# A change to a kernel

A Trainium2 kernel in Tile for eight cores. Each change is traced through the code before it is run; then its result is given, and at the end why.

## The inputs

From the reference program:

~~~python
kernel_name = 'mk_sandwich_d1_jaxref_r4_68d77b'
~~~

The reference program's inputs, by name, type and shape, before any split over the cores:

~~~text
L0_attn_x: bfloat16 [2, 4096, 256]
L0_attn_W_in: bfloat16 [256, 1024]
L0_attn_conv_w: bfloat16 [512, 1, 4]
L0_attn_conv_b: bfloat16 [512]
L0_attn_W_xproj: bfloat16 [512, 48]
L0_attn_W_dt: bfloat16 [16, 512]
L0_attn_b_dt: bfloat16 [512]
L0_attn_A_log: bfloat16 [512, 16]
L0_attn_D_skip: bfloat16 [512]
L0_attn_W_out: bfloat16 [512, 256]
L0_ffn_router: bfloat16 [256, 8]
L0_ffn_experts_gate: bfloat16 [8, 256, 128]
L0_ffn_experts_up: bfloat16 [8, 256, 128]
L0_ffn_experts_down: bfloat16 [8, 128, 256]
L0_ffn_shared_gate: bfloat16 [256, 256]
L0_ffn_shared_up: bfloat16 [256, 256]
L0_ffn_shared_down: bfloat16 [256, 256]
~~~

## The kernel

This version passes the check below. Lines that stand in the diff are not repeated here, as marked.

~~~python
import numpy as np
import concourse.bass as bass
import concourse.tile as tile
from concourse import mybir
from concourse.masks import make_identity
from concourse.expressions import smax
from contextlib import ExitStack
BF = mybir.dt.bfloat16
F32 = mybir.dt.float32
ALU = mybir.AluOpType
AF = mybir.ActivationFunctionType
NCH = 4
CH = 1024
# ... lines 14 to 20 stand in the diff
        "L0_attn_W_dt": (None, q),
        "L0_attn_b_dt": (q,),
        "L0_attn_A_log": (q, None),
        "L0_attn_D_skip": (q,),
    }
def kernel(tc, ins, outs):
    nc = tc.nc
# ... lines 28 to 67 stand in the diff
            return t16, t32
        cb16, cb32 = load_vec("cb", 4)
        S.dma_start(out=cb16[:], in_=ins["L0_attn_conv_b"].rearrange("(j p) -> p j", p=128))
# ... lines 71 to 94 stand in the diff
                                in_=ins[en][:, k * 128:(k + 1) * 128, :].rearrange("e p f -> p e f"))
# ... lines 96 to 123 stand in the diff
            rs = work.tile([128, n, 1], F32, name=name + "rs", tag="lnrs", bufs=4)
            for i, a in enumerate(src_list):
                V.bn_stats(st[:npart, i, :], a)
                V.bn_aggr(mv[:npart, i, :], st[:npart, i, :])
            if act:
                S.activation(rs[:npart], mv[:npart, :, 1:2], AF.Ln, bias=epst[:npart, 0:1])
                S.activation(rs[:npart], rs[:npart], AF.Exp, scale=-0.5)
            else:
                V.tensor_scalar(mv[:npart, :, 1:2], mv[:npart, :, 1:2], EPS, None, ALU.add)
                G.tensor_tensor(rs[:npart], mv[:npart, :, 1:2], mhalf[:npart, 0:n].unsqueeze(2), ALU.pow)
            if mask is not None:
                V.tensor_tensor(rs[:npart, 0, :], rs[:npart, 0, :], mask, ALU.mult)
            if not nbias:
                return mv, rs
            nb = work.tile([128, n, 1], F32, name=name + "nb", tag="lnnb", bufs=4)
            V.scalar_tensor_tensor(nb[:npart], mv[:npart, :, 0:1], -1.0, rs[:npart], ALU.mult, ALU.mult)
            return nb, rs
        def ln_apply(eng, dst, src, mv, rs, i, npart=128):
            if eng is V:
                eng.tensor_scalar(dst, src, mv[:npart, i, 0:1], rs[:npart, i, 0:1], ALU.subtract, ALU.mult)
            elif eng is S:
# ... lines 145 to 169 stand in the diff
            yield
            tp = psg.tile([128, 2, 2, 128], BF, name="tp", tag="g")
# ... lines 172 to 219 stand in the diff
                sl = slice(hf * 512, hf * 512 + 512)
                dp = psg.tile([128, 512], F32, name="dp", tag="g")
                T.matmul(dp[:], Wdt[:], dts[:, sl], start=True, stop=True)
                if hf == 0:
# ... lines 224 to 277 stand in the diff
            op = psg.tile([128, 2, 256], F32, name="op", tag="g")
            for b in range(2):
                for q in range(4):
                    T.matmul(op[:, b, :], yg_r[c][:, b * 4 + q, :], Wout[:, q, :], start=(q == 0), stop=(q == 3))
            nb, rs = ln_stats([op[:, b, :] for b in range(2)], 2, "l2", act=True, nbias=True)
            yield
            x1 = work.tile([128, 2, 256], F32, name="x1")
            for b in range(2):
                ln_apply(S, x1[:, b, :], op[:, b, :], nb, rs, b)
            G.tensor_tensor(x1[:], x1[:], xt[c][:], ALU.add)
            yield
            nb, rs = ln_stats([x1[:, b, :] for b in range(2)], 2, "l3", act=True, nbias=True)
            xn = work.tile([128, 2, 256], BF, name="xn2", bufs=1)
            for b in range(2):
                ln_apply(G, xn[:, b, :], x1[:, b, :], nb, rs, b)
            yield
            tp = psg.tile([128, 2, 2, 128], BF, name="tp2", tag="g")
            for k in range(2):
                for b in range(2):
                    T.transpose(tp[:, k, b, :], xn[:, b, k * 128:(k + 1) * 128], ident[:])
            xT = work.tile([128, 2, 2, 128], BF, name="xT", bufs=1)
            S.copy(xT[:], tp[:])
            lg = psg.tile([128, 2, 8], F32, name="lg", tag="g")
            for b in range(2):
                for k in range(2):
                    T.matmul(lg[:, b, :], xT[:, k, b, :], Wr[:, k, :], start=(k == 0), stop=(k == 1))
            m8 = work.tile([128, 2, 8], F32, name="m8")
            nm = work.tile([128, 2], F32, name="nm")
            for b in range(2):
                V.max(m8[:, b, :], lg[:, b, :])
            V.tensor_scalar(nm[:].unsqueeze(2), m8[:, :, 0:1], -1.0, None, ALU.mult)
            yield
            ex = work.tile([128, 2, 8], F32, name="ex")
            sm = work.tile([128, 2], F32, name="sm")
            rc = work.tile([128, 2], F32, name="rc")
            co = work.tile([128, 2, 8], F32, name="co")
            for b in range(2):
                S.activation(ex[:, b, :], lg[:, b, :], AF.Exp, bias=nm[:, b:b + 1], accum_out=sm[:, b:b + 1])
            V.reciprocal(rc[:], sm[:])
            for b in range(2):
                V.scalar_tensor_tensor(co[:, b, :], lg[:, b, :], m8[:, b, 1:2], ex[:, b, :], ALU.is_ge, ALU.mult)
                V.tensor_scalar(co[:, b, :], co[:, b, :], rc[:, b:b + 1], None, ALU.mult)
            yield
            sg = []
            for b in range(2):
                sgb = work.tile([128, 1280], BF, name="sg")
                sg.append(sgb)
                for (f0, fn) in FG:
                    gp = psg.tile([128, 512], F32, name="gp", tag="g")
# ... lines 327 to 336 stand in the diff
                    for k in range(2):
                        T.matmul(up[:, 0:fn], xT[:, k, b, :], Wgu[:, 1, k, f0:f0 + fn], start=(k == 0), stop=(k == 1))
                    e0, en = f0 // 128, fn // 128
                    if f0 == 1024:
                        V.tensor_tensor(h[:, 8:10, :].rearrange("p e f -> p (e f)"), sg[b][:, 1024:1280], up[:, 0:256], ALU.mult)
                    elif tail or f0 == 0:
                        for e in range(4):
                            V.scalar_tensor_tensor(h[:, e0 + e, :], sg[b][:, f0 + e * 128:f0 + (e + 1) * 128],
                                                   co[:, b, e0 + e:e0 + e + 1], up[:, e * 128:(e + 1) * 128], ALU.mult, ALU.mult)
                    else:
                        for e in range(4):
                            S.activation(uc[:, e0 + e, :], up[:, e * 128:(e + 1) * 128], AF.Copy,
# ... lines 349 to 449 stand in the diff
            next(pt)
        S.preload_act_table_set("silu_and_others")
        run(pt)
~~~

## The check

Each version is built for the chip and then run in the instruction-level simulator with its race detector on. The run must end, and the outputs must be finite and agree with the reference within bounds. A version can fail by a data race, a semaphore race, a deadlock, NaN or inf, wrong values, a read of memory that it has not written, or a refusal by the build. The simulator fills memory that was never written with NaN and refuses most reads of bytes that still belong to an earlier tile. Tile gives a tile its slot at its first write; tiles of one tag take their slots in the order in which the code first writes them, while other ready work may be reordered; a deadlock over slots is found when the kernel is built. The race detector takes semaphore waits and drains, with what follows from them, as order. Queue order serves between TensorE's matmuls and transposes, except in the row-tile case below; on another engine it does not order a compute instruction's write after an earlier compute instruction's read, whatever the distance. It also counts as data races, when nothing orders them, two engines on one PSUM bank and 32-partition quadrant, reads included; two matmuls from different row tiles of one tiling mode into one bank and quadrant; and two Pool instructions in which different Q7 cores both read or both write the same 16 partitions, the cores being counted from each operand's start partition. A wait on an engine's compute instruction covers its earlier compute instructions. Most reads of SBUF or PSUM bytes last written under another tensor's name are refused, padding included.

## Change 1, to the kernel above

~~~diff
--- before.py
+++ after.py
@@ -14,7 +14,8 @@
 TT = 128
 EPS = 1e-5
 LA = 5
-DAB = 7
+DAB = 8
+ENG = mybir.EngineType
 def input_shard_spec():
     q = ("core_b", "hbm")
     return {
@@ -28,40 +29,48 @@
     V, G, S, T, Y = nc.vector, nc.gpsimd, nc.scalar, nc.tensor, nc.sync
     out = outs[0]
     x = ins["L0_attn_x"]
-    mask_np = np.ones((8, 24, 1), np.float32)
-    mask_np[0, 0:6] = 0.0
+    mask_np = np.ones((8, 48, 1), np.float32)
+    mask_np[0, [0, 1, 2, 24, 25, 26]] = 0.0
     mask_tab = nc.inline_tensor(mask_np, name="halo_mask")
-    xd = [nc.dram_tensor(f"xd{c}", [96, 8, TT], BF) for c in range(NCH)]
+    xd = [nc.dram_tensor(f"xd{c}", [96, 2, 8, 64], BF) for c in range(NCH)]
+    db = nc.dram_tensor("db", [128, 8, 1024], BF)
     od = [nc.dram_tensor(f"od{c}", [8, 128, 512], BF) for c in range(NCH)]
     with ExitStack() as es:
         es.enter_context(nc.allow_non_contiguous_dma(reason="small parameter vectors"))
         es.enter_context(nc.allow_low_precision(reason="bf16 activations"))
-        es.enter_context(tc.manual_schedule(engines={mybir.EngineType.Activation}))
+        es.enter_context(tc.manual_schedule(engines={ENG.Activation, ENG.PE, ENG.DVE, ENG.Pool}))
         const = es.enter_context(tc.sbuf_pool(name="const", bufs=1))
         work = es.enter_context(tc.sbuf_pool(name="work", bufs=2))
         big = es.enter_context(tc.sbuf_pool(name="big", bufs=2))
         psy = es.enter_context(tc.psum_pool(name="psy", bufs=1))
-        psg = es.enter_context(tc.psum_pool(name="psg", bufs=6))
+        psg = es.enter_context(tc.psum_pool(name="psg", bufs=2))
+        psd = es.enter_context(tc.psum_pool(name="psd", bufs=2))
         S.preload_act_table_set("silu_and_others")
         pid = nc.sync.partition_id()
-        uz_r = [const.tile([128, 8, 256], BF, name=f"uzr{c}") for c in range(NCH)]
+        uz2 = [const.tile([128, 8, 256], BF, name=f"uzr{c}") for c in range(2)]
+        dg2 = [const.tile([128, 8, 1024], BF, name=f"dgr{c}") for c in range(2)]
+        uz_r = [uz2[c % 2] for c in range(NCH)]
+        dg_r = [dg2[c % 2] for c in range(NCH)]
         yg_r = [const.tile([128, 8, TT], BF, name=f"ygr{c}") for c in range(NCH)]
         xt = [const.tile([128, 2, 256], BF, name=f"xt{c}") for c in range(NCH)]
-        xh = const.tile([24, 256], BF, name="xh")
-        hmask = const.tile([24, 1], F32, name="hmask")
+        xh = const.tile([48, 256], BF, name="xh")
+        hmask = const.tile([48, 1], F32, name="hmask")
+        xv = x.rearrange("b (c g t) d -> c g t b d", c=NCH, g=2)
         def load_x(c):
-            Y.dma_start(out=xt[c][:], in_=x[:, bass.ds(pid * TT + c * CH, TT), :].rearrange("b t d -> t b d"))
+            for g in range(2):
+                Y.dma_start(out=xt[c][g * 64:(g + 1) * 64], in_=xv[c, g, bass.ds(pid * 64, 64)])
         load_x(0)
-        for c in range(NCH):
-            off = pid * TT + (c * CH - 3)
-            if c == 0:
-                off = smax(off, 0)
-            Y.dma_start(out=xh[c * 6:c * 6 + 6, :], in_=x[:, bass.ds(off, 3), :])
+        for b in range(2):
+            Y.dma_start(out=xh[b * 24:b * 24 + 3, :], in_=x[b, bass.ds(smax(pid * 64 - 3, 0), 3), :])
+            Y.dma_start(out=xh[b * 24 + 3:b * 24 + 24, :],
+                        in_=x[b, 509:509 + 7 * 512, :].rearrange("(k t) d -> k t d", t=512)[:, bass.ds(pid * 64, 3), :])
         Y.dma_start(out=hmask[:], in_=mask_tab[bass.ds(pid, 1), :, :].rearrange("o p f -> (o p) f"))
-        W_in_sb = const.tile([128, 2, 1024], BF, name="W_in_sb")
-        S.dma_start(out=W_in_sb[:], in_=ins["L0_attn_W_in"].rearrange("(k p) c -> p k c", p=128))
+        W_in_sb = work.tile([128, 2, 512], BF, name="W_in_sb", tag="dA", bufs=DAB)
+        S.dma_start(out=W_in_sb[:], in_=ins["L0_attn_W_in"][:, 0:512].rearrange("(k p) c -> p k c", p=128))
         cw = work.tile([128, 512, 4], BF, name="cw", tag="dA", bufs=DAB)
         S.dma_start(out=cw[:], in_=ins["L0_attn_conv_w"].rearrange("c o k -> (o c k)").partition_broadcast(128))
+        Wz = const.tile([128, 2, 512], BF, name="Wz")
+        S.dma_start(out=Wz[:], in_=ins["L0_attn_W_in"][:, 512:1024].rearrange("(k p) c -> p k c", p=128))
         def load_vec(name, n):
             t16 = const.tile([128, n], BF, name=name + "16")
             t32 = const.tile([128, n], F32, name=name + "32")
@@ -71,24 +80,33 @@
         Wx = const.tile([128, 4, 48], BF, name="Wx")
         S.dma_start(out=Wx[:], in_=ins["L0_attn_W_xproj"].rearrange("(j p) r -> p j r", p=128))
         Wdt = const.tile([48, 128], BF, name="Wdt")
-        V.memset(Wdt[:], 0.0)
-        S.dma_start(out=Wdt[0:16, :], in_=ins["L0_attn_W_dt"][:, :])
-        S.dma_start(out=Wdt[32:48, :], in_=ins["L0_attn_W_dt"][:, :])
         bd16, bd32 = load_vec("bd", 1)
-        S.dma_start(out=bd16[:], in_=ins["L0_attn_b_dt"].rearrange("(p o) -> p o", o=1))
         al16 = const.tile([128, 16], BF, name="al16")
-        S.dma_start(out=al16[:], in_=ins["L0_attn_A_log"][:, :])
         ds16, ds32 = load_vec("ds", 1)
-        S.dma_start(out=ds16[:], in_=ins["L0_attn_D_skip"].rearrange("(p o) -> p o", o=1))
-        for c in range(1, NCH):
-            load_x(c)
         Wout = const.tile([128, 4, 256], BF, name="Wout")
         Wr = const.tile([128, 2, 8], BF, name="Wr")
         Wgu = const.tile([128, 2, 2, 1280], BF, name="Wgu")
         Wd = const.tile([128, 10, 256], BF, name="Wd")
+        zt = work.tile([128, 1024], BF, name="zt", tag="dA", bufs=DAB)
+        ident = const.tile([128, 128], BF, name="ident")
+        make_identity(nc, ident[:])
+        V.memset(zt[:], 0.0)
+        V.memset(Wdt[:], 0.0)
+        Y.dma_start(out=db[:], in_=zt[:].unsqueeze(1).to_broadcast([128, 8, 1024]))
+        load_x(1)
+        Y.dma_start(out=Wdt[0:16, :], in_=ins["L0_attn_W_dt"][:, :])
+        Y.dma_start(out=Wdt[32:48, :], in_=ins["L0_attn_W_dt"][:, :])
+        Y.dma_start(out=bd16[:], in_=ins["L0_attn_b_dt"].rearrange("(p o) -> p o", o=1))
+        Y.dma_start(out=al16[:], in_=ins["L0_attn_A_log"][:, :])
+        Y.dma_start(out=ds16[:], in_=ins["L0_attn_D_skip"].rearrange("(p o) -> p o", o=1))
+        warm = psd.tile([128, 2, 512], F32, name="dbu")
+        for i in range(14):
+            T.matmul(warm[:, i % 2, :], ident[:], zt[:, 0:512], start=True, stop=True)
         def load_late():
             Y.dma_start(out=Wout[:], in_=ins["L0_attn_W_out"].rearrange("(j p) m -> p j m", p=128))
             Y.dma_start(out=Wr[:], in_=ins["L0_ffn_router"].rearrange("(k p) e -> p k e", p=128))
+            for c in range(2, NCH):
+                load_x(c)
             for w, (en, sn) in enumerate((("L0_ffn_experts_gate", "L0_ffn_shared_gate"), ("L0_ffn_experts_up", "L0_ffn_shared_up"))):
                 for k in range(2):
                     Y.dma_start(out=Wgu[:, w, k, 0:1024].rearrange("p (e f) -> p e f", e=8),
@@ -96,28 +114,26 @@
                 Y.dma_start(out=Wgu[:, w, :, 1024:1280], in_=ins[sn].rearrange("(k p) f -> p k f", p=128))
             Y.dma_start(out=Wd[:, 0:8, :], in_=ins["L0_ffn_experts_down"].rearrange("e p h -> p e h"))
             Y.dma_start(out=Wd[:, 8:10, :], in_=ins["L0_ffn_shared_down"].rearrange("(k p) h -> p k h", p=128))
-        ident = const.tile([128, 128], BF, name="ident")
-        make_identity(nc, ident[:])
         epst = const.tile([128, 1], F32, name="epst")
         V.memset(epst[:], EPS)
         mhalf = const.tile([128, 2], F32, name="mhalf")
         V.memset(mhalf[:], -0.5)
         W4 = const.tile([128, 4, 2, 512], BF, name="W4")
-        for kt in range(4):
-            for k in range(2):
-                eng = G if kt == 1 else V
-                eng.tensor_tensor(W4[:, kt, k, :], W_in_sb[:, k, 0:512], cw[:, :, kt], ALU.mult)
-        V.tensor_copy(cb32[:], cb16[:])
         Wx96 = const.tile([128, 4, 96], BF, name="Wx96")
         V.memset(Wx96[:], 0.0)
-        V.tensor_copy(Wx96[:, :, 0:32], Wx[:, :, 16:48])
-        V.tensor_copy(Wx96[:, :, 32:48], Wx[:, :, 0:16])
-        V.tensor_copy(Wx96[:, :, 64:80], Wx[:, :, 0:16])
-        V.tensor_copy(bd32[:], bd16[:])
-        V.tensor_copy(ds32[:], ds16[:])
         Aneg = const.tile([128, 16], F32, name="Aneg")
         Ddiag = const.tile([128, 128], BF, name="Ddiag")
-        V.tensor_scalar(Ddiag[:], ident[:], ds32[:, 0:1], None, ALU.mult)
+        def w4(eng, i):
+            eng.tensor_tensor(W4[:, i // 2, i % 2, :], W_in_sb[:, i % 2, 0:512], cw[:, :, i // 2], ALU.mult)
+        def small_consts():
+            V.tensor_copy(cb32[:], cb16[:])
+            V.tensor_copy(Wx96[:, :, 0:16], Wx[:, :, 32:48])
+            V.tensor_copy(Wx96[:, :, 32:48], Wx[:, :, 0:16])
+            V.tensor_copy(Wx96[:, :, 64:80], Wx[:, :, 0:16])
+        def small_consts2():
+            V.tensor_copy(bd32[:], bd16[:])
+            V.tensor_copy(ds32[:], ds16[:])
+            V.tensor_scalar(Ddiag[:], ident[:], ds32[:, 0:1], None, ALU.mult)
         def ln_stats(src_list, n, name, npart=128, mask=None, act=False, nbias=False):
             st = work.tile([128, n, 6], F32, name=name + "st", tag="lnst", bufs=4)
             mv = work.tile([128, n, 2], F32, name=name + "mv", tag="lnmv", bufs=4)
@@ -145,25 +161,31 @@
                 eng.activation(dst, src, AF.Identity, scale=rs[:npart, i, 0:1], bias=mv[:npart, i, 0:1])
             else:
                 eng.tensor_scalar(dst, src, rs[:npart, i, 0:1], mv[:npart, i, 0:1], ALU.mult, ALU.add)
-        haloT = const.tile([128, 2, 24], BF, name="haloT")
+        haloT = const.tile([128, 2, 48], BF, name="haloT")
         def halo():
-            mvh, rsh = ln_stats([xh[:, :]], 1, "h", npart=24, mask=hmask[:, 0:1])
-            xnh = const.tile([24, 256], BF, name="xnh")
-            ln_apply(V, xnh[:], xh[:], mvh, rsh, 0, npart=24)
-            hps = psg.tile([128, 2, 24], BF, name="hps", tag="g")
+            mvh, rsh = ln_stats([xh[:, :]], 1, "h", npart=48, mask=hmask[:, 0:1])
+            w4(V, 4)
+            xnh = const.tile([48, 256], BF, name="xnh")
+            ln_apply(V, xnh[:], xh[:], mvh, rsh, 0, npart=48)
+            hps = psg.tile([128, 2, 48], BF, name="hps", tag="g")
             for k in range(2):
-                T.transpose(hps[:, k, :], xnh[:, k * 128:(k + 1) * 128], ident[0:24, 0:24])
+                T.transpose(hps[:, k, :], xnh[:, k * 128:(k + 1) * 128], ident[0:48, 0:48])
             V.tensor_copy(haloT[:], hps[:])
         cc = es.enter_context(tc.collective(
             replica_groups=[list(range(8))],
-            shared_outs=[t[:] for t in uz_r] + [t[:] for t in yg_r] + [t[:] for t in xd] + [t[:] for t in od],
-            sems=4 * NCH))
-        def send(c, i, dst, src, acq, **kw):
-            inc = cc.remote_dma_broadcast_einops(dst, src, remote_sem=cc.sems[4 * c + i], **kw)
-            cc.wait_inc(cc.sems[4 * c + i], inc, acquire=[acq])
+            shared_outs=[t[:] for t in uz2] + [t[:] for t in dg2] + [t[:] for t in yg_r] + [t[:] for t in xd] + [t[:] for t in od],
+            sems=5 * NCH))
+        def send(c, i, dst, src, **kw):
+            return c, i, dst, cc.remote_dma_broadcast_einops(dst, src, remote_sem=cc.sems[5 * c + i], **kw)
+        def recv(tok, **kw):
+            c, i, dst, inc = tok
+            cc.wait_inc(cc.sems[5 * c + i], inc, acquire=[dst], **kw)
         def front(c):
             early = c == 0
             mv, rs = ln_stats([xt[c][:, b, :] for b in range(2)], 2, "l1", nbias=not early)
+            if early:
+                w4(V, 2)
+                w4(V, 3)
             xn = work.tile([128, 2, 256], BF, name="xn")
             for b in range(2):
                 ln_apply(V if early else G, xn[:, b, :], xt[c][:, b, :], mv, rs, b)
@@ -172,48 +194,79 @@
             for k in range(2):
                 for b in range(2):
                     T.transpose(tp[:, k, b, :], xn[:, b, k * 128:(k + 1) * 128], ident[:])
-            xnT = work.tile([128, 2, 2, 131], BF, name="xnT")
-            V.tensor_copy(xnT[:, :, :, 0:3], haloT[:, :, c * 6:c * 6 + 6].rearrange("p k (b i) -> p k b i", b=2))
-            S.copy(xnT[:, :, :, 3:131], tp[:])
+            xnT = work.tile([128, 2, 2, 2, 67], BF, name="xnT")
+            if early:
+                halo()
+                for i in range(5, 8):
+                    w4(V, i)
+                small_consts()
+            V.tensor_copy(xnT[:].rearrange("p k b g t -> p (k b) g t")[:, :, :, 0:3],
+                          haloT[:].rearrange("p k (b c g i) -> p (k b) c g i", b=2, c=NCH, g=2)[:, :, c])
+            S.copy(xnT[:].rearrange("p k b g t -> p (k b g) t")[:, :, 3:67],
+                   tp[:].rearrange("p k b (g t) -> p (k b g) t", g=2))
             yield
             us = work.tile([128, 8, 2, 128], BF, name="us")
             usv = us[:].rearrange("p (b j) w t -> p j w b t", b=2)
             for w in range(2):
                 for jj in range(2):
-                    ps = psg.tile([128, 2, 2, 128], F32, name="fps", tag="g")
+                    if c > 1:
+                        ps = psg.tile([128, 2, 2, 128], F32, name="fps", tag="g")
+                    elif jj == 0:
+                        pst = psd.tile([128, 4, 2, 128], F32, name="fps2", tag="dbu")
+                        ps = pst[:, 0:2]
+                    else:
+                        ps = pst[:, 2:4]
                     for j2 in range(2):
                         j = jj * 2 + j2
                         if w == 0:
                             for n in range(8):
                                 T.matmul(ps[:, j2], W4[:, n // 2, n % 2, j * 128:(j + 1) * 128],
-                                         xnT[:, n % 2, :, n // 2:n // 2 + 128], start=(n == 0), stop=(n == 7))
+                                         xnT[:, n % 2].rearrange("p b g t -> p (b g) t")[:, :, n // 2:n // 2 + 64],
+                                         start=(n == 0), stop=(n == 7))
                         else:
                             for k in range(2):
-                                T.matmul(ps[:, j2], W_in_sb[:, k, 512 + j * 128:512 + (j + 1) * 128],
-                                         xnT[:, k, :, 3:131], start=(k == 0), stop=(k == 1))
-                    if w == 0:
-                        for j2 in range(2):
-                            j = jj * 2 + j2
+                                T.matmul(ps[:, j2], Wz[:, k, j * 128:(j + 1) * 128],
+                                         xnT[:, k].rearrange("p b g t -> p (b g) t")[:, :, 3:67], start=(k == 0), stop=(k == 1))
+                    for j2 in range(2):
+                        j = jj * 2 + j2
+                        if w == 0:
                             S.activation(usv[:, j, w], ps[:, j2], AF.Silu, bias=cb32[:, j:j + 1])
-                    else:
-                        for j2 in range(2):
-                            S.activation(usv[:, jj * 2 + j2, w], ps[:, j2], AF.Silu)
-                if w == 0:
-                    xp = psg.tile([96, 2, 128], F32, name="xp", tag="g")
-                    for j in range(4):
-                        T.matmul(xp[:], Wx96[:, j, :], usv[:, j, 0], start=(j == 0), stop=(j == 3))
-                yield
-            xs = work.tile([96, 2, 4, 128], BF, name="xs")
+                        else:
+                            S.activation(usv[:, j, w], ps[:, j2], AF.Silu)
+                    if c > 1:
+                        yield
+            xp = psg.tile([96, 2, 128], F32, name="xp", tag="g")
+            for j in range(4):
+                T.matmul(xp[:], Wx96[:, j, :], usv[:, j, 0], start=(j == 0), stop=(j == 3))
+            pb = psg.tile([128, 2, 16], F32, name="pb", tag="g")
+            for b in range(2):
+                for j in range(4):
+                    T.matmul(pb[:, b, :], us[:, b * 4 + j, 0, :], Wx[:, j, 16:32], start=(j == 0), stop=(j == 3))
+            bs = work.tile([128, 2, 16], BF, name="bs")
+            S.copy(bs[:], pb[:])
+            for b in range(2):
+                for g in range(2):
+                    Y.dma_start(out=bass.AP(db, g * 64 * 8192 + b * 4096, [[8192 + 16, 64], [1024, 4], [1, 16]]),
+                                in_=bs[g * 64:g * 64 + 64, b].unsqueeze(1).to_broadcast([64, 4, 16]))
+            xs = work.tile([96, 2, 4, 128], BF, name="xs", bufs=1)
             for b in range(2):
                 S.copy(xs[0:64, b], xp[0:64, b].unsqueeze(1).to_broadcast([64, 4, 128]))
                 V.tensor_tensor(xs[64:96, b], xp[64:96, b].unsqueeze(1).to_broadcast([32, 4, 128]),
                                 xs[32:64, b], ALU.subtract)
-            send(c, 0, xd[c][:], xs[:].rearrange("p b q t -> p (b q) t"), xd[c][:], rearrange="R p S t -> S p R t")
-            send(c, 1, uz_r[c][:], us[:].rearrange("p s w t -> p s (w t)"), uz_r[c][:], rearrange="R p S f -> S p R f")
-        delta, vv = {}, {}
+            if c > 1:
+                yield
+            recv(send(c, 0, xd[c][:], xs[:].rearrange("p b q (g t) -> p (b q) g t", g=2), rearrange="R p S g t -> S p g R t"))
+            recv(send(c, 1, uz_r[c][:], us[:].rearrange("p s w t -> p s (w t)"), rearrange="R p S f -> S p R f"))
+            if c == 0:
+                yield
+            recv(send(c, 4, dg_r[c][:], db[:], rearrange="R p S f -> S p R f"))
+        delta, vTs = {}, {}
+        dts0 = []
         def pre(c):
             dts = work.tile([48, CH], BF, name="dts", bufs=1)
-            Y.dma_start(out=dts[:], in_=xd[c][32:80].rearrange("p r t -> p (r t)"))
+            if c == 0:
+                dts0.append(dts)
+            Y.dma_start(out=dts[:], in_=xd[c][32:80].rearrange("p g r t -> p (g r t)"))
             yield
             dl = work.tile([128, CH], F32, name="delta")
             for hf in range(2):
@@ -224,54 +277,67 @@
                     S.preload_act_table_set("softplus")
                 S.activation(dl[:, sl], dp[:], AF.Softplus, bias=bd32[:, 0:1])
             S.preload_act_table_set("natural_log_exp_and_others")
-            v = work.tile([128, 8, 128], BF, name="v")
-            G.tensor_tensor(v[:], dl[:].rearrange("p (r t) -> p r t", r=8), uz_r[c][:, :, 0:128], ALU.mult)
-            delta[c], vv[c] = dl, v
-        bct = {}
-        def bc_load(g):
+            v = work.tile([128, 8, 128], BF, name="v", bufs=1)
+            for g in range(2):
+                (V if c == 0 else G).tensor_tensor(v[:, :, g * 64:(g + 1) * 64], dl[:, g * 512:(g + 1) * 512].rearrange("p (r t) -> p r t", r=8),
+                                uz_r[c][:, :, g * 64:(g + 1) * 64], ALU.mult)
+            delta[c] = dl
+            yield
+            vp = psg.tile([128, 8, 128], BF, name="vp", tag="g")
+            for r in range(8):
+                T.transpose(vp[:, r, :], v[:, r, :], ident[:])
+            vT = work.tile([128, 8, 128], BF, name="vT")
+            S.copy(vT[:], vp[:])
+            vTs[c] = vT
+        cts = {}
+        def c_load(g):
             c, n = divmod(2 * g, 16)
-            bt = big.tile([128, 2, CH], BF, name="Bbc", tag="Bbc", bufs=3)
-            Y.dma_start(out=bt[:], in_=xd[c][n:n + 2].rearrange("n r t -> n (r t)").partition_broadcast(128))
             ct = big.tile([128, 2, CH], BF, name="Cbc", tag="Cbc", bufs=3)
-            Y.dma_start(out=ct[:], in_=xd[c][16 + n:18 + n].rearrange("n r t -> n (r t)").partition_broadcast(128))
-            bct[g] = (bt, ct)
+            Y.dma_start(out=ct[:], in_=xd[c][n:n + 2].rearrange("n g r t -> n (g r t)").partition_broadcast(128))
+            cts[g] = ct
         dAt = {}
         def exp_(s):
             c, n = divmod(s, 16)
             dA = work.tile([128, CH], F32, name="dA", tag="dA", bufs=DAB)
             S.activation(dA[:], delta[c][:], AF.Exp, scale=Aneg[:, n:n + 1])
             dAt[s] = dA
-        yps, hls = {}, {}
-        cur = {}
-        def step(s):
+        yps, hls, dps, hcs = {}, {}, {}, {}
+        def fill(s):
             c, n = divmod(s, 16)
-            i = n % 2
-            bt, ct = bct[s // 2]
+            dp = psd.tile([128, 2, 512], F32, name="dbu")
+            dgv = dg_r[c][:].rearrange("p r (t n) -> p r n t", n=16)
+            for r in range(8):
+                for g in range(2):
+                    T.matmul(dp[:, g, r * 64:r * 64 + 64], vTs[c][g * 64:g * 64 + 64, r, :],
+                             dgv[g * 64:g * 64 + 64, r, n, :], start=True, stop=True)
+            dps[s] = dp
+        def scan(s):
+            c, n = divmod(s, 16)
+            if n == 0:
+                hls[c] = work.tile([128, 16], BF, name="hls")
+            h = big.tile([128, CH], BF, name="h", bufs=3)
+            V.tensor_tensor_scan(h[:], dAt[s][:], dps[s][:].rearrange("p g f -> p (g f)"),
+                                 0.0 if c == 0 else hls[c - 1][:, n:n + 1], ALU.mult, ALU.add)
+            hc = work.tile([128, CH], BF, name="hc", bufs=3)
+            G.tensor_tensor(hc[:], h[:], cts[s // 2][:, n % 2, :], ALU.mult)
+            if c < NCH - 1:
+                G.tensor_copy(hls[c][:, n:n + 1], h[:, CH - 1:CH])
+            hcs[s] = hc
+        def yacc(s):
+            c, n = divmod(s, 16)
             if n == 0:
                 yps[c] = psy.tile([128, 2, 512], F32, name="yp")
-                hls[c] = work.tile([128, 16], BF, name="hls")
                 for hf in range(2):
-                    T.matmul(yps[c][:, hf, :], Ddiag[:], uz_r[c][:, hf * 4:hf * 4 + 4, 0:128], start=True, stop=False)
-            if i == 0:
-                dBu = big.tile([128, 2, CH], BF, name="dBu")
-                V.tensor_tensor(dBu[:], vv[c][:].rearrange("p r t -> p (r t)").unsqueeze(1).to_broadcast([128, 2, CH]),
-                                bt[:], ALU.mult)
-                cur["dBu"] = dBu
-                cur["h"] = big.tile([128, 2, CH], BF, name="h")
-            h = cur["h"]
-            V.tensor_tensor_scan(h[:, i, :], dAt[s][:], cur["dBu"][:, i, :],
-                                 0.0 if c == 0 else hls[c - 1][:, n:n + 1], ALU.mult, ALU.add)
-            if c < NCH - 1:
-                if i == 1:
-                    G.tensor_copy(hls[c][:, n - 1:n + 1].unsqueeze(2), h[:, :, CH - 1:CH])
-            hc = work.tile([128, CH], BF, name="hc", bufs=3)
-            G.tensor_tensor(hc[:], h[:, i, :], ct[:, i, :], ALU.mult)
+                    T.matmul(yps[c][:, hf, :], Ddiag[:], uz_r[c][:, :, hf * 64:hf * 64 + 64], start=True, stop=False)
             for hf in range(2):
-                T.matmul(yps[c][:, hf, :], ident[:], hc[:, hf * 512:(hf + 1) * 512], start=False, stop=(n == 15))
+                T.matmul(yps[c][:, hf, :], ident[:], hcs[s][:, hf * 512:(hf + 1) * 512], start=False, stop=(n == 15))
+        ytok = {}
         def fin(c):
-            yg = work.tile([128, 8, 128], BF, name="yg")
-            V.tensor_tensor(yg[:], yps[c][:].rearrange("p h (r t) -> p (h r) t", t=128), uz_r[c][:, :, 128:256], ALU.mult)
-            send(c, 2, yg_r[c][:], yg[:], yg_r[c][:], rearrange="R p S t -> S p R t")
+            yg = work.tile([128, 8, 128], BF, name="yg", bufs=1)
+            for g in range(2):
+                V.tensor_tensor(yg[:, :, g * 64:g * 64 + 64], yps[c][:, g].rearrange("p (r t) -> p r t", r=8),
+                                uz_r[c][:, :, 128 + g * 64:192 + g * 64], ALU.mult)
+            ytok[c] = send(c, 2, yg_r[c][:], yg[:], rearrange="R p S t -> S p R t")
         FG = ((0, 512), (512, 512), (1024, 256))
         def post(c):
             tail = c == NCH - 1
@@ -327,10 +393,10 @@
                     for k in range(2):
                         T.matmul(gp[:, 0:fn], xT[:, k, b, :], Wgu[:, 0, k, f0:f0 + fn], start=(k == 0), stop=(k == 1))
                     S.activation(sgb[:, f0:f0 + fn], gp[:, 0:fn], AF.Silu)
-            yield
-            fo = psg.tile([128, 2, 256], F32, name="fo", tag="g")
-            for b in range(2):
-                h = work.tile([128, 10, 128], BF, name="ffh")
+                    yield
+            ff = work.tile([128, 2, 256], F32, name="ff", bufs=1)
+            for b in range(2):
+                h = sg[b][:].rearrange("p (e f) -> p e f", e=10)
                 uc = work.tile([128, 10, 128], BF, name="ffu", bufs=1)
                 for (f0, fn) in FG:
                     up = psg.tile([128, 512], F32, name="up", tag="g")
@@ -349,101 +415,140 @@
                                          scale=co[:, b, e0 + e:e0 + e + 1])
                         V.tensor_tensor(h[:, e0:e0 + 4, :], sg[b][:, f0:f0 + 512].rearrange("p (e f) -> p e f", e=4),
                                         uc[:, e0:e0 + 4, :], ALU.mult)
-                yield
+                    yield
                 hT = work.tile([128, 10, 128], BF, name="hT", bufs=1)
                 for e0, en in ((0, 5), (5, 5)):
                     hp = psg.tile([128, 5, 128], BF, name="hp", tag="g")
                     for e in range(en):
                         T.transpose(hp[:, e, :], h[:, e0 + e, :], ident[:])
                     S.copy(hT[:, e0:e0 + en, :], hp[:, 0:en, :])
+                yield
+                fo = psg.tile([128, 256], F32, name="fo", tag="g")
                 for e in range(10):
-                    T.matmul(fo[:, b, :], hT[:, e, :], Wd[:, e, :], start=(e == 0), stop=(e == 9))
+                    T.matmul(fo[:], hT[:, e, :], Wd[:, e, :], start=(e == 0), stop=(e == 9))
+                S.copy(ff[:, b, :], fo[:])
                 yield
-            mv, rs = ln_stats([fo[:, b, :] for b in range(2)], 2, "l4", nbias=not tail)
+            mv, rs = ln_stats([ff[:, b, :] for b in range(2)], 2, "l4", nbias=not tail)
             x2 = work.tile([128, 2, 256], F32, name="x2", bufs=1)
             ob = work.tile([128, 2, 256], BF, name="ob")
             for b in range(2):
-                ln_apply(V if tail else S, x2[:, b, :], fo[:, b, :], mv, rs, b)
+                ln_apply(V if tail else G, x2[:, b, :], ff[:, b, :], mv, rs, b)
             (V if tail else G).tensor_tensor(ob[:], x2[:], x1[:], ALU.add)
-            send(c, 3, od[c][:], ob[:].rearrange("p b d -> p (b d)"), od[c][:], repeat="R p f -> S R p f")
-            yield
-            for b in range(2):
-                Y.dma_start(out=out[b, c * CH:(c + 1) * CH, :].rearrange("(r p) d -> r p d", r=8),
-                            in_=od[c][:, :, b * 256:(b + 1) * 256])
+            recv(send(c, 3, od[c][:], ob[:].rearrange("p b d -> p (b d)"), repeat="R p f -> S R p f"))
+            yield
+            for b in range(2):
+                for g in range(2):
+                    Y.dma_start(out=out[b, c * CH + g * 512:c * CH + (g + 1) * 512, :].rearrange("(r t) d -> r t d", r=8),
+                                in_=od[c][:, g * 64:g * 64 + 64, b * 256:(b + 1) * 256])
         def run(g):
             for _ in g:
                 pass
-        halo()
-        run(front(0))
+        w4(G, 0)
+        w4(V, 1)
+        f0 = front(0)
+        for _ in range(3):
+            next(f0, None)
         load_late()
-        f1 = front(1)
-        next(f1)
-        next(f1)
-        next(f1)
-        next(f1)
-        next(f1, None)
+        small_consts2()
         p0 = pre(0)
         next(p0)
-        bc_load(0)
-        bc_load(1)
-        run(p0)
-        S.activation(Aneg[:], al16[:], AF.Exp)
-        V.tensor_scalar(Aneg[:], Aneg[:], -1.0, None, ALU.mult)
-        NS = 16 * NCH
-        for s in range(LA):
-            exp_(s)
+        c_load(0)
+        c_load(1)
+        dchk = const.tile([48, 1], BF, name="dchk")
         gens = {}
         def adv(kind, c):
             if kind == "silu":
                 S.preload_act_table_set("silu_and_others")
-                return
-            if kind == "exp":
-                S.preload_act_table_set("natural_log_exp_and_others")
-                return
-            if not 0 <= c < NCH:
-                return
-            mk = {"F": front, "P": post, "D": pre}[kind]
-            if (kind, c) not in gens:
-                gens[(kind, c)] = mk(c)
-            next(gens[(kind, c)], None)
-        plan = {n: [] for n in range(16)}
-        def at(n, *a):
-            plan[n].append(a)
-        at(1, "F", 2)
-        at(2, "P", -1)
-        at(3, "P", -1)
-        at(3, "F", 2)
-        at(4, "P", -1)
-        at(4, "D", 1)
-        at(5, "P", -1)
-        at(6, "P", -1)
-        at(7, "silu", 0)
-        at(7, "P", -1)
-        at(7, "F", 2)
-        at(8, "F", 2)
-        at(8, "D", 1)
-        at(9, "F", 2)
-        at(9, "P", -1)
-        at(10, "P", -1)
-        at(11, "P", -1)
-        at(12, "P", -1)
-        at(13, "P", -1)
-        at(14, "P", -1)
+            elif kind == "fin":
+                if c >= 0:
+                    fin(c)
+            elif kind == "ywait":
+                if c >= 0:
+                    recv(ytok[c], block_collective=True)
+            elif 0 <= c < NCH:
+                mk = {"F": front, "P": post, "D": pre}[kind]
+                if (kind, c) not in gens:
+                    gens[(kind, c)] = mk(c)
+                next(gens[(kind, c)], None)
+        gens[("F", 0)] = f0
+        f1 = gens[("F", 1)] = front(1)
+        next(f1)
+        next(f1)
+        G.tensor_copy(dchk[:], dts0[0][:, 0:1])
+        run(f0)
+        run(f1)
+        next(p0)
+        S.activation(Aneg[:], al16[:], AF.Exp)
+        V.tensor_scalar(Aneg[:], Aneg[:], -1.0, None, ALU.mult)
+        run(p0)
+        NS = 16 * NCH
+        ne = [0]
+        def exps(upto):
+            while ne[0] <= min(upto, NS - 1):
+                exp_(ne[0])
+                ne[0] += 1
+        exps(LA - 1)
+        fill(0)
+        pa = {n: [] for n in range(16)}
+        pb = {n: [] for n in range(16)}
+        def at(d, n, *acts):
+            for a in acts:
+                k, _, dd = a.partition(":")
+                d[n].append((k, int(dd or 0)))
+        at(pa, 0, "P:-2")
+        at(pa, 1, "P:-2")
+        at(pa, 2, "fin:-1", "P:-2")
+        at(pa, 3, "F:2", "P:-2")
+        at(pa, 5, "ywait:-1", "F:1", "P:-1")
+        at(pb, 5, "F:2")
+        at(pa, 6, "P:-1")
+        at(pa, 7, "P:-1", "P:-2")
+        at(pb, 7, "D:1")
+        at(pa, 8, "P:-1")
+        at(pa, 9, "P:-1", "silu", "F:2")
+        at(pb, 9, "F:2")
+        at(pa, 10, "F:2", "F:2", "P:-1")
+        at(pb, 10, "P:-1", "P:-1")
+        at(pa, 11, "P:-1", "P:-1", "P:-1")
+        at(pb, 11, "D:1")
+        at(pa, 12, "F:2", "P:-1")
+        at(pb, 12, "P:-1")
+        at(pa, 13, "D:1", "P:-1")
+        at(pb, 13, "P:-1")
+        at(pa, 14, "P:-1", "P:-1")
+        at(pa, 15, "P:-1")
+        def target(s):
+            c, n = divmod(s, 16)
+            if n < 8:
+                return s + LA
+            if n < 11:
+                return c * 16 + 15
+            return s + LA
         for s in range(NS):
             c, n = divmod(s, 16)
-            if n % 2 == 0 and s // 2 + 2 < NS // 2:
-                bc_load(s // 2 + 2)
-            if s + LA < NS:
-                exp_(s + LA)
-            step(s)
-            for kind, dc in plan[n]:
-                if kind == "silu" and c == NCH - 1 and False:
+            for kind, dc in pa[n]:
+                if kind == "F" and dc == 1 and c == 0:
                     continue
                 adv(kind, c + dc)
-                if kind == "D" and n == 8 and c == NCH - 1:
-                    adv("exp", 0)
-            if n == 15:
-                fin(c)
+            if n % 2 == 0 and s // 2 + 2 < NS // 2:
+                c_load(s // 2 + 2)
+            if n != 11:
+                exps(target(s))
+            if s + 1 < NS:
+                fill(s + 1)
+            scan(s)
+            if s >= 2:
+                yacc(s - 2)
+            for kind, dc in pb[n]:
+                adv(kind, c + dc)
+            if n == 11:
+                exps(target(s))
+        yacc(NS - 2)
+        yacc(NS - 1)
+        fin(NCH - 1)
+        for _ in range(30):
+            adv("P", NCH - 2)
+        recv(ytok[NCH - 1])
         S.preload_act_table_set("natural_log_exp_and_others")
         pt = post(NCH - 1)
         for _ in range(5):
~~~

### Trace

1. Hunks in diff order.
- Constants: `DAB` 7→8, `ENG`.
- Setup: 48-row halo and mask, `xd` as [96,2,8,64], DRAM `db`; PE, DVE and Pool in code order; `psg` 6→2 slots, new `psd` with 2; `uz2`/`dg2` shared by chunks c and c+2; W_in split into `W_in_sb` (tag dA) and `Wz`.
- Loads: moved to `Y`; `zt` zeroes `db`; `warm` matmuls.
- W4 and small constants become functions; Wx96 columns change.
- `halo`, `send`/`recv`: 5 semaphores per chunk.
- `front`: 67-wide `xnT`, `pb`/`bs` diagonal into `db`, third send.
- `pre`: `v`, `vT`; `c_load`; `fill`/`scan`/`yacc` replace `step`.
- `post`: more yields, `h` aliases `sg`, `fo` copied to `ff`, output by g.
- Schedule: `pa`, `pb`, `exps`, `target`.

2. PSUM space. `psy` takes 2 banks, `psg` 2, and `psd` 2 slots of [128,2,512] F32, 4 banks. That is 8, exactly full. `pst` [128,4,2,128] F32 is 4096 B, so it fits a `dbu` slot. `warm` and `fill` give `name="dbu"`, the tag `pst` names; the kernel names tiles this way throughout.

3. SBUF, since `dg2` adds 32768 B. Const: uz2 8192, dg2 32768, yg 8192, xt 4096, Wz 2048, W4 8192, Wgu 10240, Wd 5120, Wout 2048, the rest about 4 KB: about 85 KB. Work: dA 32768, us 8192, delta 8192, hc 6144, sg 5120, vT and x1 4096 each, others about 27 KB: about 96 KB. Big: 12288 + 6144. The total is near 199,000 B against about 212,992 usable, so it fits.

4. Halo indices. Row = b*24 + (c*2+g)*3 + i. For k=0..6 the source starts at 509+512k+64·pid, three tokens before block k+1; block 0 uses the clamped offset, masked on core 0 at rows 0–2 and 24–26. `haloT` is split `(b c g i)` with c=4, g=2, which agrees. The destination [21,256] takes a [7,3,256] source: equal counts in the same order.

5. W4 completeness: `w4(G, 0)`, `w4(V, 1)`, then 2,3 in `front(0)`, 4 in `halo`, 5–7 before the copies into `xnT`. All eight precede the first conv matmul. `small_consts` also precedes the Silu bias and Wx96 reads.

6. Diagonal B. `bass.AP(db, g*64*8192 + b*4096, [[8192 + 16, 64], [1024, 4], [1, 16]])` puts token t of half g in row g*64+t, columns t*16..t*16+15, shards b*4..b*4+3. The rest is zero from `zt`. `fill` reads `(t n)` with n fixed: a 64×64 diagonal. Its product with `vT` rows g*64.. gives v[t]·B[t,n] at `dp[:, g, r*64+t]`; the scan's g,r,t order is token order and equals delta's `(g r t)`. All 2×512 columns are written.

7. Do the row tiles in `fill` collide? K=64 at partitions 0 and 64 gives two row tiles. The Trainium skill's PSUM page says different row tiles must not write one bank at once. Here g picks the bank: `dp[:, g, ...]` is 512 F32, exactly 2 KiB. Rows 0–63 write only the first bank and rows 64–127 only the second, also when a slot recurs. The K=48 tiles in `psg` all start at partition 0. This closes. Several `start=True` in one bank clear bits, but each column block is one complete matmul, so nothing accumulated is lost.

8. Two `g` slots under in-order engines: does a tile living across a yield starve a third? In `post`, op lives P1→P2 and lg P4→P5. P1 falls at pa5, P2 at pa6; between them pb5 runs front's second step, one `tp`: two live. P4 falls at pa8 (tp2, then lg), P5 is first at pa9, before `F:2`; pb8 is empty. `xp`/`pb` at pa12 are two, with none outstanding. In `front(0)`, `tp` and `hps` make two. gp, up, hp and fo each end within their step. No cycle.

9. `dbu` slots: `fill(s+1)` precedes `scan(s)`, so tiles s and s+1 live; s-1 was scanned. At s=15, `fill(16)` needs vTs[1], made at pa13 (the third D step; the others at pb7 and pb11). At s=63 the guard skips it.

10. Other rings. dA: at n=8 `exps` goes to 15, tiles 8..15 being exactly eight, with scan(7) already issued. n=11 runs `exps` after pb11 set delta[c+1]. hc: `scan(s)` reuses s-3, whose yacc ran at s-1. Cbc: pairs g, g+1, g+2 in three slots. hls: hls[c+1] reuses hls[c-1], last read by chunk c. psy: `fin:-1` at pa2 follows yacc(16c-1) at s=16c+1 and precedes yacc(16c).

11. Can another core overwrite `uz2`/`dg2` while chunk c-1's data is still read there? Front(c+1) needs eight steps: 3, pb5, 9, pb9, 10, 10, 12 are seven in chunk c-1, and the eighth, with all sends, is `F:1` at pa5 of chunk c. Just before it, `ywait:-1` runs `recv(ytok[c-1], block_collective=True)`, needing y of c-1 from every core. Each y send follows `fin`, which follows all yacc, scan, fill and uz reads of that chunk. So c+1 overwrites c-1's buffer only after all readers end. For c=0 both are skipped, as fronts 0 and 1 ran earlier with separate buffers. The builder's blocking is not printed, but the argument names it.

12. `db` reuse: `run(f0)` sends chunk 0 before `run(f1)` writes the next diagonal; f1 had stopped before `pb`. Front(2) writes at chunk 0 n=12 and sends at chunk 1 n=5; front(3) writes at chunk 1 n=12. Code order is right, and Tile draws the write-after-read edges.

13. Startup: Pool waits in `G.tensor_copy(dchk[:], dts0[0][:, 0:1])` for chunk 0's xd. Every core has sent xd and uz before it, so no ring of waits forms. Semaphores 5c+i are used once each, with i in 0..4.

14. xd rows: 0–15 C, 32–47 dt, 64–79 its remainder; `dts` takes 32:80 and Wdt is zero in rows 16–31. `c_load` reads n:n+2. Late loads: xd[c+1] arrives from n=5, before pb7 and n=12.

15. `post` has 23 steps: 18 at `P:-1`, five at `P:-2` (0,1,2,3,7). In-place `h` over `sg` reads and writes identical elements. Silu steps P6–P11 fall at 10–11 after `silu`; softplus at pb11 follows them. The tail's five `next(pt)` still end at P5.

16. Operands: the scan has one PSUM input (`dps`) and one SBUF input. Pool touches SBUF only: `ff` replaces `fo` before `ln_apply(G)`. Output rows g*512 + r*64 + t agree with `od`. `fin` reads z at 128+g*64, matching yps[:, g].

17. No fault stands. The riskiest new access is the remote refill of `uz2`/`dg2`, closed by `recv(ytok[c], block_collective=True)`. Residual risk lies in DRAM-source broadcast and builder checks not printed. The forecast is a pass.

Verdict before the run: it passes the check (chance of passing: 77 in 100).

### Result

The version passed the check.

## Why change 1 passed

A near version produced NaN or inf:

~~~text
concourse.bass_interp.WorkerFailure: Worker process crashed during simulation: 1 (exit code 1), 2 (exit code 1), 3 (exit code 1), 4 (exit code 1), 5 (exit code 1), 6 (exit code 1), 7 (exit code 1), 8 (exit code 1)
Worker 1 raised bass_rust.NonfiniteError: xd2 has 49152 nan elements, 100%
(The other workers' errors are in this exception's `raised`, and on stderr.)
~~~

From that version to this one:

~~~diff
--- before.py
+++ after.py
@@ -236,6 +236,4 @@
                     if c > 1:
                         yield
-            if c > 1:
-                yield
             xp = psg.tile([96, 2, 128], F32, name="xp", tag="g")
             for j in range(4):
~~~

What the near version breaks is the call count that drives `front`. For c > 1 the generator needs eight calls: one yield after the norm, one after `xnT`, four in the `w`/`jj` loop and one after `xs` make seven, and the eighth call issues all three sends. The plan gives exactly eight: `F:2` seven times in one chunk (n = 3, 5, 9, 9, 10, 10, 12), then `"F:1"` once at n = 5 of the next, after `"ywait:-1"`.

The near version has one more `if c > 1: yield`, before `xp`. The eighth call then stops at the yield after `xs`, and no ninth call exists, so `send(c, 0, xd[c][:], ...)` is never made for chunk 2. Its `recv` stands in the same statement, and only a declared count makes a later read of `xd[2]` wait; with none declared, the read goes ahead instead of hanging. At n = 7 of chunk 1, `D:1` starts `pre(2)`, whose DMA reads `xd[c][32:80]`: 48·2·8·64 = 49152 elements, the count in "xd2 has 49152 nan elements, 100%". The message names no instruction, but the code reads `xd` only there and in `c_load`, which takes 2048 distinct elements a call and comes to chunk 2 later, at n = 12. The simulator fills unwritten memory with NaN, by the check's text.

The rule comes from the code: a step exists only if the plan calls it. In the passing version `ywait` also holds the later sends, because `block_collective=True` runs as a Pool wait, so the refill of `uz2` and `dg2` follows their last readers.

On a chip. No chip run of this version is shown, and a pass in the simulator leaves that open.

The trace in hindsight. The forecast was right. Step 11 decided it: its recount of eight steps against seven `F:2` calls and one `F:1` call is the count that the near version breaks, and step 14 puts the arrival of `xd[c+1]` before its first read. Step 11 left the builder's blocking behaviour open; the settled rule on `block_collective=True` supports its argument. The space estimate of step 3 and the slot count of step 8 agree with a build that succeeded, and the feared trouble with the DRAM-source broadcast did not appear in the simulator.

To carry over. When a change spreads a generator over a hand-written plan of `next` calls, count its yields for each branch against the planned calls, and check that the call holding the send comes before the first read of what it sends.
